# A change to a kernel

A Trainium2 kernel in raw Bass. Each change is traced through the code before it is run; then its result is given, and at the end why.

## The kernel

This version passes the check below. Parts that the changes do not touch are left out, as marked.

~~~python
from contextlib import ExitStack
import numpy as np
import concourse.bass as bass
from concourse import mybir
F32 = mybir.dt.float32
BF16 = mybir.dt.bfloat16
ACT = mybir.ActivationFunctionType
ALU = mybir.AluOpType
ds = bass.ds
P = 128
CM = 64
ROWS = 8
HALF = ROWS // 2
BANK = 512
CREDIT = 3
# ... lines 16 to 18 left out
TAPS = [(0, 0), (0, -1), (0, 1), (-1, 0), (1, 0), (-1, -1), (-1, 1), (1, -1), (1, 1)]
TERM_TAPS = (1, 2)
VECTOR_TAPS = (3, 4, 5, 6)
CHAIN = 1 + len(TERM_TAPS) + len(VECTOR_TAPS)
HOST_COLS = ["mag_b", "mag_gamma", "mag_beta", "mag_mean", "mag_var", "ph_b", "ph_gamma", "ph_beta", "ph_mean", "ph_var",
# ... lines 24 to 30 stand in the diff
def pipelined(eng, count, stages):
    deepest = max(lag for lag, _ in stages)
    def step(t, parity, whole):
        for lag, stage in stages:
            if whole or 0 <= t - lag < count:
                stage(t - lag, (parity - lag) % 2)
    start = min(deepest + 1, count)
    pairs = (count - 1 - start) // 2
    for t in range(start):
        step(t, t % 2, False)
    if pairs >= 2:
        with eng.Fori(0, pairs, 1) as k:
            for u in range(2):
                step(2 * k + (start + u), (start + u) % 2, True)
        start += 2 * pairs
    for t in range(start, count + deepest):
        step(t, t % 2, False)
def build(nc, t, out):
    B, _, S, _ = t["x"].shape
    NB = S // ROWS
    N = S * S
    BLK = ROWS * S
    HC = HALF * S
    SP = S + 2
    NT = BLK // P
    REGION = max(SP * SP, 25 * BLK // 2)
    QUARTER = BLK // 4
    GROUP = HALF * SP
    REP = 4 * GROUP
    scratch = {c: nc.dram_tensor("scratch_" + c, [P, SP * SP], F32).ap() for c in ("cpe1", "dwc", "lepe")}
    def done(i, b):
        return i * NB + (b + (1 + CREDIT))
    def steps(i, b, each, step):
        return i * (NB * each) + (b * each + step)
    def landed(i, b, p):
        return i * (8 * NB) + (b * 8 + (16 - 8 * p))
    ctx = ExitStack()
    with ctx:
# ... lines 69 to 72 left out
        psum = ctx.enter_context(nc.psum_tensor("psum", [P, 8, BANK], F32))
        def pair(bank):
            return psum[:, bank:bank + 2, 0:HC]
        bu_flat = psum[:, 4:6, :].rearrange("p a c -> p (a c)")[:, 0:BLK]
        def rows_of(ap):
            return ap.rearrange("p a (r w) -> p a r w", w=S)
        R = [sb(f"region{k}", [P, REGION]) for k in range(4)]
        def padded(k):
            return R[k][:, 0:SP * SP].rearrange("p (h w) -> p h w", w=SP)
        def flat(k, b):
            return R[k][:, ds(BLK * b, BLK)]
        def prow(k, b, dh=0, dw=0, rows=ROWS, skip=0):
            return padded(k)[:, ds(ROWS * b + (1 + dh + skip), rows), 1 + dw:1 + dw + S]
        work = sb("work", [P, 6 * BLK + 2 * REP])
        def tile(n):
            return work[:, n * BLK:(n + 1) * BLK]
        def region_tile(k, n):
            return R[k][:, n * BLK:(n + 1) * BLK]
        def halves(ap):
            return ap.rearrange("p (a c) -> p a c", a=2)
# ... lines 93 to 95 left out
        def mat(name, cols=P, rows=P, dt=F32):
            names[name] = sb("m_" + name, [rows, cols], dt)
            return names[name]
        ident = mat("ident")
        cen128 = mat("cen128")
        avg128 = mat("avg128")
        headmask = mat("headmask")
# ... lines 103 to 109 stand in the diff
        w_B = [mat(f"w_B{n}") for n in range(2)]
        w_C = [mat(f"w_C{n}") for n in range(2)]
        cen64 = mat("cen64")
        w_l1out = mat("w_l1out")
# ... lines 114 to 122 left out
        w3 = mat("w3", 9 * P, dt=BF16)
# ... lines 124 to 136 left out
        def col(name, n=0, rows=slice(0, P)):
            return cols[rows, at[name] + n:at[name] + n + 1]
        def tap_weight(conv, tap):
            return col("taps", 9 * convs.index(conv) + tap_column(tap))
        def chain_tap(eng, i, conv, n, k, tile_of):
            def stage(b, p):
                tgt = by_row(tile_of(p))
                eng.wait_ge(tap_done[n - 1], tapped(i, b))
                eng.scalar_tensor_tensor(out=tgt, in0=prow(k, b, *TAPS[n]), scalar=tap_weight(conv, TAPS[n]), in1=tgt,
                                         op0=ALU.mult, op1=ALU.add).then_inc(tap_done[n], 1)
# ... lines 147 to 150 left out
        def signal(name, owner):
            s = sem(name)
            block_signals.append((s, owner))
            return s
# ... lines 155 to 161 left out
        l0_high = signal("l0_high", "v")
        l0_mm = signal("l0_mm", "p")
# ... lines 164 to 170 stand in the diff
        b_taps = [signal(f"b_taps{n}", "g" if n == 1 else "v") for n in range(1, 5)]
        b_mm = signal("b_mm", "p")
# ... lines 173 to 187 left out
        d_gate = signal("d_gate", "g")
# ... lines 189 to 211 left out
        image_begun = sem("image_begun")
# ... lines 213 to 238 left out
        rows_seen = sem("rows_seen")
        side_taps = sem("side_taps")
        v_shifted = [sem(f"v_shifted{n}") for n in range(2)]
        g_fc1 = signal("g_fc1", "p")
        g_gelu = signal("g_gelu", "a")
        g_fc2 = signal("g_fc2", "p")
        g_x3 = signal("g_x3", "v")
# ... lines 246 to 253 left out
        g_sign = signal("g_sign", "a")
        h_mm = signal("h_mm", "p")
        h_scale = signal("h_scale", "a")
        h_store = [sem(f"h_store{n}") for n in range(2)]
        borders = sem("borders")
# ... lines 259 to 263 left out
        def credit(eng, owner):
            for s, o in block_signals:
                if o == owner:
                    eng.sem_inc(s, CREDIT * (4 if s is g_fc1 or s is g_gelu else 1))
            for n, s in enumerate(tap_done):
                if owner == ("a" if n == 0 else "g" if n in TERM_TAPS else "v"):
                    eng.sem_inc(s, CREDIT)
        def all_done(eng, i, *signals):
            eng.wait_ge(ready, 1)
            for s in signals:
# ... lines 274 to 280 stand in the diff
        cv2Ts = R[0][0:CM, 640:768]
        xp_r = R[1][0:RANK, 0:4 * P]
        dt_r = R[1][0:RANK, 512:512 + 4 * P]
        bc_r = R[1][0:2, 1024:1024 + 4 * P]
# ... lines 285 to 292 left out
        raw_act = R[3][:, 256:384]
        raw_fc1 = R[3][:, 384:896]
        loads = [
            (ident[:, :], t["c_ident"]), (cen128[:, :], t["c_cen128"]), (avg128[:, :], t["c_avg128"]),
# ... lines 297 to 304 stand in the diff
            (w_q[:, :], t["qk_w"][:, 0:P]), (w_k[:, :], t["qk_w"][:, P:2 * P]),
            (w_out[:, :], t["outproj_w"]), (kb_row, t["kb_row"]), (half_ones, t["c_half"]),
# ... lines 307 to 331 left out
        def following(b):
            return b if isinstance(b, int) and b == NB - 1 else b + 1
        def kcs(p):
            return R[3][:, (2 + 2 * p) * BLK:(4 + 2 * p) * BLK].rearrange("p (n c) -> p n c", n=NT)
        def tok_table(p, which):
            v = region_tile(3, 6 + p).rearrange("p (s n j) -> p s n j", s=2, n=NT)[:, which]
            return v.unsqueeze(3).broadcast_to((P, NT, CM, 2))
        def by_pairs(ap):
            return ap.rearrange("p n (j e) -> p n j e", e=2)
# ... lines 341 to 347 stand in the diff
            v = psum[:, 3 * p:3 * p + 3, :].rearrange("p a c -> p (a c)")[:, 0:NT * 2 * P]
            return v.rearrange("p (n c) -> p n c", c=2 * P)
# ... lines 350 to 358 left out
        high = [R[2][:, 5 * BLK + p * 9 * S:5 * BLK + (p + 1) * 9 * S].rearrange("p (r w) -> p r w", w=S)
# ... lines 360 to 368 left out
        def _(sp):
# ... lines 370 to 372 left out
            for dst, src in late_loads:
                sp.dma_start(dst, src).then_inc(late_loaded, 16)
# ... lines 375 to 385 stand in the diff
                    sp.dma_start(region_tile(3, 6 + p), t["tab_tok"][ds(b, 1), :, :].rearrange("a p n -> (a p) n"))\
                        .then_inc(f1_tab[p], 16)
                def stored_rows(b):
                    return ds(ROWS * SP * b, (ROWS + 2 if isinstance(b, int) and b == NB - 1 else ROWS) * SP)
                def fetch_shifted(conv, b, p, landed_sem):
                    for q in range(4):
                        rows = scratch[conv][:, ds(ROWS * SP * b + 2 * SP * q, GROUP)]
                        sp.dma_start(shifted_rows(p)[32 * q:32 * q + 32, :].rearrange("c (j x) -> c j x", j=4),
                                     rows.rearrange("(j c) x -> c j x", j=4)).then_inc(landed_sem, 16)
                def rows_landed(stored, b, p):
                    if is_first(b):
                        sp.wait_ge(stored[p], landed(i, b, p))
                        sp.sem_inc(rows_seen, 1)
                    if not (isinstance(b, int) and b == NB - 1):
                        sp.wait_ge(stored[1 - p], landed(i, b + 1, 1 - p))
# ... lines 401 to 421 left out
                def store_v(b, p):
                    sp.wait_ge(e2_v, done(i, b))
                    sp.dma_start(scratch["lepe"][:, stored_rows(b)], R[0][:, stored_rows(b)]).then_inc(v_stored, 16)
                def load_shifted(b, p):
                    if is_first(b):
                        sp.wait_ge(e2_conv, done(i, NB - 1))
                        sp.sem_inc(rows_seen, 1)
                    sp.wait_ge(f2_conv, done(i, b - 2))
                    if is_first(b):
                        sp.sem_inc(rows_seen, 1)
                        sp.wait_ge(v_stored, i * (16 * NB) + 16 * NB)
                    fetch_shifted("lepe", b, p, v_shifted[p])
                def load_ch_table(b, p):
                    sp.wait_ge(f2_qc, done(i, b - 2))
# ... lines 436 to 447 stand in the diff
                pipelined(sp, NB, [(0, load_tok_table)])
                for b in range(2):
                    load_shifted(b, b)
                all_done(sp, i, f1_kv)
# ... lines 452 to 465 stand in the diff
                    g.memset(image[:, 1:SP - last, 0:1], 0.0)
                    g.memset(image[:, 1:SP - last, SP - 1:SP], 0.0).then_inc(borders, 1)
                all_done(g, i - 1, *G_ALL)
                g.sem_inc(image_begun, 1)
                clear_frame(padded(3), last=2)
                def first_sum(b, p):
                    g.wait_ge(b_first, done(i, b))
                    g.wait_ge(b_second, done(i, b))
# ... lines 474 to 479 stand in the diff
                        g.wait_ge(c["step"], done(i, b))
                        g.wait_ge(c["bu"], done(i, b - 2))
                        g.tensor_tensor(tile(2 + p), tile(p), flat(2, sweep_block(sweep, b)), ALU.mult)\
                            .then_inc(c["du"], 1)
                    def add_y(b, p):
                        y = flat(3, sweep_block(sweep, b))
                        g.wait_ge(c["hc"], done(i, b))
                        g.tensor_tensor(y, y, tile(4 + p), ALU.add).then_inc(c["y"], 1)
                    if sweep == 0:
                        pipelined(g, NB, [(0, du)])
# ... lines 490 to 498 stand in the diff
                        g.wait_ge(term_done[n], termed(i, b))
                        g.wait_ge(tap_done[n - 1], tapped(i, b))
                        g.tensor_tensor(chain_tile(conv, n, p), chain_tile(conv, n - 1, p), chain_tile(conv, n, p),
                                        ALU.add).then_inc(tap_done[n], 1)
# ... lines 503 to 506 left out
                def ksum(b, p):
# ... lines 508 to 511 left out
                    else:
                        g.wait_ge(f1_ksum, done(i, b - 1))
                        g.tensor_tensor(region_tile(3, 10), region_tile(3, 10), tile(p), ALU.add).then_inc(f1_ksum, 1)
                pipelined(g, NB, [(3, ksum)])
                def turned(b, p):
                    g.wait_ge(f2_phiz, done(i, b))
                    g.wait_ge(f2_tab[p], landed(i, b, p))
                    g.wait_ge(f2_num, done(i, b - 2))
                    g.tensor_tensor(region_tile(3, 4 + p), tile(p), region_tile(3, 2 * p), ALU.mult).then_inc(f2_qc, 1)
                    g.tensor_tensor(region_tile(3, 6 + p), tile(p), region_tile(3, 2 * p + 1), ALU.mult).then_inc(f2_qs, 1)
                def ta(b, p):
                    g.wait_ge(f2_lepe, done(i, b))
                    g.tensor_tensor(tile(2 + p), tile(2 + p), flat(2, b), ALU.mult).then_inc(f2_ta, 1)
                pipelined(g, NB, [(3, ta), (1, turned)])
                taps = [add_term("cpe2", tap) for tap in TERM_TAPS]
# ... lines 527 to 533 stand in the diff
            a.wait_ge(setup_loaded, 16 * len(loads))
            a.wait_ge(setup_vec, 2)
            a.activation(col("root"), col("mag_var"), ACT.Sqrt, bias=col("eps"))
            a.activation(col("root2"), col("ph_var"), ACT.Sqrt, bias=col("eps"))
            a.activation(w3[:, :], w3_T, ACT.Sign)
            a.activation(w3_nat, w3_nat, ACT.Abs, accum_out=col("w3_s"))
# ... lines 540 to 547 stand in the diff
                    a.activation(low_pos[p], low, ACT.Relu, bias=col("mag_o"), scale=col("mag_s"))
                    a.activation(low_neg[p], low, ACT.Relu, bias=col("mag_no"), scale=col("mag_ns"))
# ... lines 550 to 562 stand in the diff
                    turned = R[2][CM:P, 0:N].rearrange("p (w h) -> p h w", h=S)[:, ds(ROWS * b, ROWS), :]
# ... lines 564 to 570 stand in the diff
                            .then_inc(signal_of, 1)
                for p in range(2):
                    a.wait_ge(h_store[p], i * (8 * NB) + 16)
                pipelined(a, NB, [(0, first_terms), (3, silu_u)])
                for sweep in range(2):
                    c = c_sets[sweep]
                    def soft(b, p):
# ... lines 578 to 582 left out
                        a.activation(halves(tile(p)), pair(2 * p), ACT.Abs, bias=col(f"l1_dtb{sweep}")).then_inc(c["abs"], 1)
                        a.wait_ge(c["abs"], done(i, b))
                        a.activation(tile(p), tile(p), ACT.Exp, scale=-1.0).then_inc(c["exp"], 1)
# ... lines 586 to 610 left out
                def first_tap(conv, k, tile_of, free):
                    def stage(b, p):
                        free(b)
                        a.activation(by_row(tile_of(p)), prow(k, b), ACT.Identity, scale=tap_weight(conv, TAPS[0]),
                                     bias=col(conv + "_b")).then_inc(tap_done[0], 1)
# ... lines 616 to 622 left out
                def term(conv, n, k, used):
                    def stage(b, p):
                        if n == TERM_TAPS[-1]:
                            a.wait_ge(used, done(i, b - 2))
                        else:
                            a.wait_ge(tap_done[n + 1], tapped(i, b - 2))
                        a.activation(by_row(chain_tile(conv, n, p)), prow(k, b, *TAPS[n]), ACT.Copy,
                                     scale=tap_weight(conv, TAPS[n])).then_inc(term_done[n], 1)
# ... lines 631 to 640 left out
                def cpe1_centre(b, p):
                    a.wait_ge(d_out, done(i, b))
                    a.wait_ge(e1["t"], done(i, b - 2))
                    a.activation(by_row(tile(p)), prow(0, b), ACT.Identity, scale=tap_weight("cpe1", TAPS[0]),
                                 bias=col("cpe1_b")).then_inc(e1["centre"], 1)
# ... lines 646 to 648 left out
                def silu_act(b, p):
                    a.wait_ge(e2_mm, done(i, b))
                    a.activation(halves(flat(2, b)), pair(2), ACT.Silu, bias=col("act_o")).then_inc(e2_act, 1)
                def silu_v(b, p):
                    a.wait_ge(e2_sum, done(i, b))
                    a.activation(prow(0, b), by_row(tile(2 + p)), ACT.Silu).then_inc(e2_v, 1)
                def dwc_centre(b, p):
                    a.wait_ge(e2_ti, done(i, b))
# ... lines 657 to 663 stand in the diff
                    a.wait_ge(f1_mm, done(i, b - 2))
                    a.activation(by_row(region_tile(3, p)), prow(0, b), ACT.Copy).then_inc(f1_stage, 1)
                def key_exp(b, p):
# ... lines 667 to 671 left out
                    a.activation(by_tile(tile(4 + p)), kin[:, :, P:2 * P], ACT.Copy).then_inc(f1_vT, 1)
# ... lines 673 to 688 left out
                def lepe_centre(b, p):
                    a.wait_ge(f2_lepe, done(i, b - 2))
                    a.activation(by_row(tile(4 + p)), prow(0, b), ACT.Identity, scale=tap_weight("lepe", TAPS[0]),
                                 bias=col("lepe_b")).then_inc(f2_centre, 1)
# ... lines 693 to 697 left out
                def g_root(b, p):
                    a.preload_act_table_set("natural_log_exp_and_others")
                    a.wait_ge(g_var, done(i, b))
                    a.activation(halves(tile(2 + p)), pair(6), ACT.Ln, bias=col("eps")).then_inc(g_log, 1)
                    a.wait_ge(g_log, done(i, b))
                    a.activation(tile(2 + p), tile(2 + p), ACT.Exp, scale=-0.5).then_inc(g_rstd, 1)
                def gelu(j):
                    def stage(b, p):
                        a.wait_ge(g_fc1, steps(i, b, 4, 4 * CREDIT + j + 1))
                        a.activation(halves(tile(4 + j)), pair(0), ACT.Gelu, bias=col("fc1_o", j)).then_inc(g_gelu, 1)
                    return stage
                def sign(b, p):
                    a.wait_ge(g_x3, done(i, b))
                    a.activation(signs()[:, ds(ROWS * b + 1, ROWS), 1:1 + S],
                                 flat(3, b).rearrange("p (r w) -> p r w", w=S), ACT.Sign).then_inc(g_sign, 1)
                all_done(a, i, f2_lepe, f2_ta)
# ... lines 714 to 731 stand in the diff
                pe.matmul(psum[:, 1, P * (k // 2):P * (k // 2) + P], xp_r[:, P * k:P * (k + 1)], dt_r[:, P * k:P * (k + 1)],
# ... lines 733 to 740 stand in the diff
                last = pe.matmul(psum[:, 3, 4 + j:5 + j], raw_fc1[:, P * j:P * (j + 1)], col("n2_b"), start=True, stop=True)
            last.then_inc(setup_pe, 1)
            pe.wait_ge(ready, 1)
            def product(bank, terms):
                for s in range(2):
                    for n, (weights, moving) in enumerate(terms):
                        last = pe.matmul(psum[:, bank + s, 0:HC], weights[:, :], moving(s),
                                         start=(n == 0), stop=(n == len(terms) - 1))
                return last
            def flat_rows(k, b):
                return lambda s: R[k][:, ds(BLK * b + HC * s, HC)]
            def image_rows(k, b, dh=0, dw=0):
                return lambda s: prow(k, b, dh, dw, rows=HALF, skip=HALF * s)
            def static(ap):
                return lambda s: ap[:, HC * s:HC * (s + 1)]
            def shifted_taps(conv, bank, p, fresh):
                rows = shifted_rows(p).rearrange("p (j r w) -> p j r w", j=4, w=SP)
                for dw in range(3):
                    for j in range(4):
                        for s in range(2):
                            c0, half = P * dw + 32 * j, slice(CM * s, CM * s + CM)
# ... lines 762 to 782 stand in the diff
                    product(2 * p, [(dwl1, image_rows(3, b, *scan_tap(5))), (same_half, static(tile(6 + p)))])\
                        .then_inc(b_mm, 1)
                pipelined(pe, NB, [(3, l1_conv)])
                for sweep in range(2):
                    c = c_sets[sweep]
                    def dt(b, p):
                        pe.wait_ge(c["step"], done(i, b - 2))
                        product(2 * p, [(w_dt[sweep], flat_rows(2, sweep_block(sweep, b)))]).then_inc(c["dt"], 1)
# ... lines 791 to 844 left out
                def keys(b, p):
# ... lines 846 to 849 left out
                    for n in range(NT):
                        tokens = region_tile(3, p)[:, P * n:P * (n + 1)]
                        pe.matmul(kin[:, n, 0:P], tokens, w_k[:, :], start=True, stop=True)
                        last = pe.transpose(kin[:, n, P:2 * P], tokens, ident[:, :])
                    last.then_inc(f1_mm, 1)
                def kv_sum(b, p):
# ... lines 856 to 858 left out
                    for n in range(NT):
                        first = isinstance(b, int) and b == 0 and n == 0
                        final = isinstance(b, int) and b == NB - 1 and n == NT - 1
                        last = pe.matmul(psum[:, 6, 0:2 * P], tile(4 + p)[:, P * n:P * (n + 1)], kcs(p)[:, n, :],
# ... lines 863 to 872 left out
                for n in range(NT):
                    last = pe.matmul(psum[:, 6, 300:301], region_tile(3, 10)[:, P * n:P * (n + 1)], col("one"),
# ... lines 875 to 889 left out
                def attend(b, p):
# ... lines 891 to 893 left out
                    for s in range(2):
                        pe.matmul(psum[:, 4 + s, 0:HC], kv[:, :], static(region_tile(3, 4 + p))(s), start=True, stop=False)
                        last = pe.matmul(psum[:, 4 + s, 0:HC], kv_rot[:, :], static(region_tile(3, 6 + p))(s), start=False,
# ... lines 897 to 915 left out
                def up(j):
                    def stage(b, p):
                        if j == 0:
                            pe.wait_ge(g_tn, done(i, b))
                        pe.wait_ge(g_gelu, steps(i, b, 4, 4 * CREDIT + j))
                        product(0, [(fc1[:, P * j:P * (j + 1)], flat_rows(2, b))]).then_inc(g_fc1, 1)
                    return stage
                def down(j):
                    def stage(b, p):
                        if j == 0:
                            pe.wait_ge(g_x3, done(i, b - 1))
                        pe.wait_ge(g_gelu, steps(i, b, 4, 4 * CREDIT + j + 1))
                        for s in range(2):
                            last = pe.matmul(psum[:, 4 + s, 0:HC], fc2[:, P * j:P * (j + 1)], static(tile(4 + j))(s),
                                             start=(j == 0), stop=(j == 3))
                        if j == 3:
                            last.then_inc(g_fc2, 1)
# ... lines 933 to 950 stand in the diff
            count = [0]
            def link(ins):
# ... lines 953 to 976 left out
            v.tensor_scalar(col("nalpha"), col("alpha"), -1.0, None, ALU.mult)
            for n in range(2):
                v.tensor_scalar(col(f"l1_A{n}"), col(f"l1_A{n}"), -1.0, None, ALU.mult)
            v.tensor_scalar(col("w3_s"), col("w3_s"), 1.0 / (9 * P), None, ALU.mult)
# ... lines 981 to 993 left out
            for conv in shifted:
                for dw in range(3):
                    for j in range(4):
                        c0 = P * dw + 32 * j
                        v.tensor_scalar(shifted[conv][:, c0:c0 + 32], shift_mask[:, :], reptaps[conv][:, 3 * j + dw:3 * j + dw + 1],
                                        None, ALU.mult)
            v.tensor_scalar(dwl1[:, :], same_half[:, :], col("l1taps", 5), None, ALU.mult)
            v.tensor_scalar(w_in[:, :], raw_in, col("n1_g"), None, ALU.mult)
# ... lines 1002 to 1023 stand in the diff
                    quads = quad_sum[p].rearrange("p (r w) -> p r w", w=S // 2)
                    wide = low_wide[p].rearrange("p (r w e) -> p r w e", w=S // 2, e=2)
                    wrows = low_wide[p].rearrange("p (r w) -> p r w", w=S)
                    v.wait_ge(x_in[p], landed(i, b, p))
                    v.tensor_tensor(pairs, xr[:, :, 0::2], xr[:, :, 1::2], ALU.add).then_inc(l0_steps, 1)
                    v.wait_ge(l0_steps, steps(i, b, 3, 1))
                    v.tensor_tensor(quads, pairs[:, 0::2, :], pairs[:, 1::2, :], ALU.add).then_inc(l0_steps, 1)
                    v.wait_ge(l0_steps, steps(i, b, 3, 2))
# ... lines 1032 to 1034 left out
                    v.wait_ge(l0_steps, steps(i, b, 3, 3))
                    v.tensor_tensor(high[p][:, 1:1 + ROWS, :].rearrange("p (r e) w -> p r e w", e=2),
                                    xr.rearrange("p (r e) w -> p r e w", e=2),
                                    wrows.unsqueeze(2).broadcast_to((P, HALF, 2, S)), ALU.subtract)
                    v.tensor_tensor(high[p][:, 0, :], xr[:, ROWS - 1, :], wrows[:, HALF - 1, :], ALU.subtract)\
                        .then_inc(l0_high, 1)
# ... lines 1041 to 1046 stand in the diff
                                           op0=ALU.mult, op1=ALU.add).then_inc(l0_join, 1)
                    v.wait_ge(l0_join, steps(i, b, 3, 1))
                    v.tensor_copy(out_low.rearrange("p (r w e) -> p r w e", w=S // 2, e=2),
                                  lows.unsqueeze(3).broadcast_to((P, HALF, S // 2, 2))).then_inc(l0_join, 1)
                    v.wait_ge(l0_join, steps(i, b, 3, 3))
                    v.tensor_tensor(prow(0, b).rearrange("p (r e) w -> p r e w", e=2),
# ... lines 1053 to 1063 stand in the diff
                        v.wait_ge(b_taps[n - 2], done(i, b))
                        if n == 4:
                            v.wait_ge(b_mm, done(i, b - 2))
                        v.scalar_tensor_tensor(out=by_row(tile(6 + p)) if n == 4 else sofar,
                                               in0=prow(3, b, *scan_tap(n)), scalar=col("l1taps", n), in1=sofar,
                                               op0=ALU.mult, op1=ALU.add).then_inc(b_taps[n - 1], 1)
                    return stage
                pipelined(v, NB, [(2, scan_tap_stage(n)) for n in (2, 3, 4)])
                for sweep in range(2):
                    c = c_sets[sweep]
                    edge = BLK - 1 if sweep == 0 else 0
                    def step_size(b, p):
                        v.wait_ge(c["log"], done(i, b))
                        v.wait_ge(c["relu"], done(i, b))
                        v.tensor_tensor(halves(tile(p)), halves(tile(p)), pair(2 * p), ALU.add).then_inc(c["step"], 1)
# ... lines 1079 to 1096 left out
                def rows(b, p):
# ... lines 1098 to 1104 left out
                def residual(b, p):
                    v.wait_ge(d_mm, done(i, b))
                    for s in range(2):
                        x = prow(0, b, rows=HALF, skip=HALF * s)
                        last = v.scalar_tensor_tensor(out=x, in0=pair(6)[:, s].rearrange("p (r w) -> p r w", w=S),
# ... lines 1110 to 1122 left out
                def side_tap(conv, k, acc, n, centre):
                    def stage(b, p):
                        if n == 1:
                            v.wait_ge(centre, done(i, b))
                        else:
                            v.wait_ge(side_taps, sided(i, conv, b, 1))
                        v.scalar_tensor_tensor(out=by_row(tile(acc + p)), in0=prow(k, b, *TAPS[n]),
                                               scalar=tap_weight(conv, TAPS[n]), in1=by_row(tile(acc + p)),
                                               op0=ALU.mult, op1=ALU.add).then_inc(side_taps, 1)
# ... lines 1132 to 1195 left out
                def residual2(b, p):
                    v.wait_ge(f2_out, done(i, b))
                    for s in range(2):
                        x = prow(1, b, rows=HALF, skip=HALF * s)
                        last = v.scalar_tensor_tensor(out=x, in0=pair(6)[:, s].rearrange("p (r w) -> p r w", w=S),
# ... lines 1201 to 1205 left out
                def tap_7(b, p):
                    acc = by_row(chain_tile("cpe2", 2, p))
                    v.wait_ge(tap_done[-1], tapped(i, b))
                    v.scalar_tensor_tensor(out=acc, in0=prow(1, b, *TAPS[7]), scalar=tap_weight("cpe2", TAPS[7]), in1=acc,
                                           op0=ALU.mult, op1=ALU.add).then_inc(g_tap7, 1)
                def tap_8(b, p):
                    v.wait_ge(g_tap7, done(i, b))
                    v.scalar_tensor_tensor(out=by_row(flat(3, b)), in0=prow(1, b, *TAPS[8]),
                                           scalar=tap_weight("cpe2", TAPS[8]), in1=by_row(chain_tile("cpe2", 2, p)),
                                           op0=ALU.mult, op1=ALU.add).then_inc(g_t, 1)
                def g_normalise(b, p):
                    v.wait_ge(g_rstd, done(i, b))
                    v.tensor_tensor(halves(flat(2, b)), halves(tile(2 + p)), pair(2), ALU.mult).then_inc(g_tn, 1)
                def x3(b, p):
                    v.wait_ge(g_fc2, done(i, b))
                    v.scalar_tensor_tensor(out=halves(flat(3, b)), in0=pair(4), scalar=col("fc2_b"),
                                           in1=halves(flat(3, b)), op0=ALU.add, op1=ALU.add).then_inc(g_x3, 1)
# ... lines 1223 to 1228 stand in the diff
    eye = (c == d).astype(f)
    same_half = (c % CM == d % CM).astype(f)
    cen64 = same_half - f(1 / CM)
# ... lines 1232 to 1234 left out
    half = np.zeros((2, P), f)
# ... lines 1236 to 1250 left out
def layout(x):
    g = {k: np.asarray(v) for k, v in x.items()}
    l0 = {k[8:]: v for k, v in g.items() if k.startswith("L0_conv_")}
    l1 = {k[8:]: v for k, v in g.items() if k.startswith("L1_conv_")}
    l2 = {k[8:]: v for k, v in g.items() if k.startswith("L2_conv_")}
    w3 = g["L3_conv_weight"]
# ... lines 1257 to 1299 left out
~~~

## The check

Each version is built for the chip and then run in the instruction-level simulator with its race detector on. The run must end, and the outputs must be finite and agree with the reference within bounds. A version can fail by a data race, a semaphore race, a deadlock, NaN or inf, wrong values, a read of memory that it has not written, or a refusal by the build. The simulator fills memory that was never written with NaN and refuses most reads of bytes that still belong to an earlier tile.

## Change 1, to the kernel above

~~~diff
--- before.py
+++ after.py
@@ -24,7 +24,7 @@
              "alpha", "l1_dtb0", "l1_dtb1", "l1_A0", "l1_A1", "l1_gb", "l1_scale", "l1_cb", "l1_cv1b", "cv2_b",
              "cpe1_b", "n1_g", "n1_b", "in_b", "act_b", "dwc_b", "q_b", "lepe_b", "out_b", "cpe2_b", "n2_g", "n2_b",
              "fc2_b", "fc1_b", "taps", "l1taps", "l1_D"]
-CHIP_COLS = ["fc1_o", "mag_s", "mag_o", "mag_ns", "mag_no", "ph_s", "ph_o", "ph_ns", "ph_no", "nalpha", "xc_b", "z_b",
+CHIP_COLS = ["fc1_o", "mag_s", "mag_o", "mag_ns", "mag_no", "ph_s", "ph_o", "ph_ns", "ph_no", "nalpha", "xz_b",
              "in_o", "act_o", "q_b1", "q_nb", "w3_s", "spare", "zero", "one", "eps", "tiny", "Dsum", "root", "root2"]
 def tap_column(tap):
     return 3 * (tap[0] + 1) + tap[1] + 1
@@ -103,7 +103,7 @@
         rot = mat("rot")
         rotT = mat("rotT")
         ph_a, ph_b, magT = mat("ph_a"), mat("ph_b"), mat("magT")
-        w_xc, w_z = mat("w_xc"), mat("w_z")
+        w_xz = mat("w_xz")
         same_half = mat("same_half")
         dwl1 = mat("dwl1")
         w_dt = [mat(f"w_dt{n}") for n in range(2)]
@@ -164,7 +164,6 @@
         l0_relu = signal("l0_relu", "a")
         l0_out = signal("l0_out", "v")
         a_mm = signal("a_mm", "p")
-        a_xc = signal("a_xc", "v")
         a_act = signal("a_act", "a")
         b_first = signal("b_first", "a")
         b_second = signal("b_second", "a")
@@ -274,7 +273,7 @@
                 k = 4 if s is g_fc1 or s is g_gelu else 1
                 eng.wait_ge(s, i * (NB * k) + (NB + CREDIT) * k)
         G_ALL = (g_fc1, g_gelu, g_fc2, g_x3, g_sign)
-        rhs_l1 = R[0][0:CM, 0:4 * CM]
+        rhs_l1 = R[0][0:CM, 0:2 * CM]
         cv1 = R[0][0:CM, 256:384]
         opj2 = R[0][0:CM, 384:512]
         cv2T = R[0][0:CM, 512:640]
@@ -297,8 +296,7 @@
             (headmask[:, :], t["c_headmask"]), (rot[:, :], t["c_rot"]), (rotT[:, :], t["c_rotT"]),
             (cen64[:, :], t["c_cen64"]), (same_half[:, :], t["c_e2"]),
             (ph_a[:, :], t["ph_aT"]), (ph_b[:, :], t["ph_bT"]), (magT[:, :], t["magT"]),
-            (rhs_l1[:, 0:64], t["inprojT"][:, 0:64]), (rhs_l1[:, 64:128], t["inprojT"][:, 0:64]),
-            (rhs_l1[:, 128:192], t["inprojT"][:, 64:128]), (rhs_l1[:, 192:256], t["inprojT"][:, 64:128]),
+            (rhs_l1, t["inprojT"]),
             (cv1, t["cv1_w"]), (opj2[:, 0:64], t["out_proj"]), (opj2[:, 64:128], t["out_proj"]), (cv2T, t["cv2T"]),
             (raw_in, t["inproj_w"]), (raw_act, t["actproj_w"]), (raw_fc1, t["fc1_w"]),
             (fc2[:, :].rearrange("p (j o) -> p j o", j=4), t["fc2_w"].rearrange("(j p) o -> p j o", p=P)),
@@ -341,7 +339,7 @@
         def by_tile(ap):
             return ap.rearrange("p (n c) -> p n c", n=NT)
         def signs():
-            return R[1][:, :].bitcast(BF16)[:, 0:SP * SP].rearrange("p (h w) -> p h w", w=SP)
+            return R[0][:, :].bitcast(BF16)[:, SP * SP:2 * SP * SP].rearrange("p (h w) -> p h w", w=SP)
         def pad_rows(k, b, parts, up=0):
             return padded(k)[parts, ds(ROWS * b + (1 - up), ROWS), 1:1 + S].rearrange("p (a r) w -> p a r w", a=2)
         def token_psum(p):
@@ -375,11 +373,26 @@
             for p in range(2):
                 sp.sem_inc(h_store[p], 16)
             sp.wait_ge(ready, 1)
-            with sp.Fori(0, B, 1) as i:
-                def load_x(b, p):
-                    sp.wait_ge(l0_high, done(i, b - 2))
+            def load_x(i):
+                def stage(b, p):
+                    if isinstance(b, int) and b < 2:
+                        if not isinstance(i, int):
+                            sp.wait_ge(g_fc1, steps(i - 1, b, 4, 4 * CREDIT + 4))
+                    else:
+                        if isinstance(b, int) and b == 2:
+                            all_done(sp, i - 1, *G_ALL)
+                            sp.sem_inc(rows_seen, 1)
+                        sp.wait_ge(l0_high, done(i, b - 2))
                     sp.dma_start(x_tile[p], t["x"][ds(i, 1), :, ds(ROWS * b, ROWS), :]
                                  .rearrange("a c h w -> (a c) (h w)")).then_inc(x_in[p], 16)
+                return stage
+            def store(i):
+                def stage(b, p):
+                    sp.wait_ge(h_scale, done(i, b))
+                    sp.dma_start(out[ds(i, 1), :, ds(ROWS * b, ROWS), :].rearrange("a c h w -> (a c) (h w)"),
+                                 tile(p)).then_inc(h_store[p], 16)
+                return stage
+            def middle(i):
                 def load_tok_table(b, p):
                     sp.wait_ge(f1_kc, done(i, b - 2))
                     sp.wait_ge(f1_ks, done(i, b - 2))
@@ -436,12 +449,6 @@
                     sp.wait_ge(f2_qs, done(i, b - 2))
                     sp.dma_start(R[3][:, 2 * p * BLK:(2 * p + 2) * BLK],
                                  t["tab_ch"][ds(b, 1), :, :].rearrange("a p n -> (a p) n")).then_inc(f2_tab[p], 16)
-                def store(b, p):
-                    sp.wait_ge(h_scale, done(i, b))
-                    sp.dma_start(out[ds(i, 1), :, ds(ROWS * b, ROWS), :].rearrange("a c h w -> (a c) (h w)"),
-                                 tile(p)).then_inc(h_store[p], 16)
-                all_done(sp, i - 1, *G_ALL)
-                pipelined(sp, NB, [(0, load_x)])
                 pipelined(sp, NB, [(2, load_x_shifted), (0, store_x)])
                 pipelined(sp, NB, [(2, load_ti_shifted), (0, store_ti)])
                 pipelined(sp, NB, [(0, store_v)])
@@ -452,14 +459,19 @@
                 for b in range(2):
                     load_ch_table(b, b)
                 pipelined(sp, NB - 2, [(0, lambda b, p: load_ch_table(b + 2, p)), (0, lambda b, p: load_shifted(b + 2, p))])
-                pipelined(sp, NB, [(0, store)])
+            pipelined(sp, NB, [(0, load_x(0))])
+            with sp.Fori(0, B - 1, 1) as i:
+                middle(i)
+                pipelined(sp, NB, [(0, load_x(i + 1)), (1, store(i))])
+            middle(B - 1)
+            pipelined(sp, NB, [(0, store(B - 1))])
             for p in range(2):
                 sp.wait_ge(h_store[p], 16 + B * NB // 2 * 16)
         @block.gpsimd
         def _(g):
             credit(g, "g")
             g.wait_ge(ready, 1)
-            with g.Fori(0, B, 1) as i:
+            def middle(i):
                 def clear_frame(image, last=1):
                     g.memset(image[:, 0:1, :], 0.0)
                     g.memset(image[:, SP - last:SP, :], 0.0)
@@ -474,6 +486,9 @@
                     g.wait_ge(b_taps[3], done(i, b - 2))
                     g.tensor_tensor(tile(4 + p), tile(p), tile(2 + p), ALU.add).then_inc(b_taps[0], 1)
                 pipelined(g, NB, [(1, first_sum)])
+                all_done(g, i - 1, h_mm)
+                g.sem_inc(image_begun, 1)
+                clear_frame(padded(0))
                 for sweep in range(2):
                     c = c_sets[sweep]
                     def du(b, p):
@@ -490,9 +505,8 @@
                     else:
                         pipelined(g, NB, [(2, add_y), (0, du)])
                 def gate(b, p):
-                    z = flat(1, b)[0:CM]
                     g.wait_ge(d_norm, done(i, b))
-                    g.tensor_tensor(z, tile(2 + p)[0:CM], z, ALU.mult).then_inc(d_gate, 1)
+                    g.tensor_tensor(flat(1, b)[0:CM], tile(2 + p)[CM:P], flat(1, b)[CM:P], ALU.mult).then_inc(d_gate, 1)
                 pipelined(g, NB, [(0, gate)])
                 def add_term(conv, n):
                     def stage(b, p):
@@ -527,7 +541,8 @@
                 pipelined(g, NB, [(0, tap) for tap in taps])
                 all_done(g, i, g_t)
                 clear_frame(signs())
-                clear_frame(padded(0))
+            with g.Fori(0, B, 1) as i:
+                middle(i)
         @block.scalar
         def _(a):
             credit(a, "a")
@@ -540,8 +555,8 @@
             a.activation(col("l1_A0"), col("l1_A0"), ACT.Exp)
             a.activation(col("l1_A1"), col("l1_A1"), ACT.Exp).then_inc(setup_act, 1)
             a.wait_ge(ready, 1)
-            with a.Fori(0, B, 1) as i:
-                def relus(b, p):
+            def relus(i):
+                def stage(b, p):
                     a.wait_ge(l0_mm, done(i, b))
                     a.wait_ge(l0_out, done(i, b - 2))
                     low = psum[:, 2, 0:QUARTER]
@@ -550,13 +565,23 @@
                     a.activation(halves(hs_pos[p]), pair(0), ACT.Relu, bias=col("ph_o"), scale=col("ph_s"))
                     a.activation(halves(hs_neg[p]), pair(0), ACT.Relu, bias=col("ph_no"), scale=col("ph_ns"))\
                         .then_inc(l0_relu, 1)
-                def silu_z(b, p):
+                return stage
+            def silu_z(i):
+                def stage(b, p):
                     a.wait_ge(a_mm, done(i, b))
-                    a.activation(pad_rows(3, b, slice(CM, P), up=1), rows_of(pair(3))[CM:P], ACT.Identity,
-                                 bias=col("xc_b", rows=slice(CM, P)))
-                    a.activation(halves(flat(1, b)), pair(5), ACT.Silu, bias=col("z_b")).then_inc(a_act, 1)
-                a.wait_ge(borders, i * 5 + 1)
-                pipelined(a, NB, [(3, silu_z), (0, relus)])
+                    for half, up in ((slice(0, CM), 0), (slice(CM, P), 1)):
+                        a.activation(pad_rows(3, b, half, up=up), rows_of(pair(3))[0:CM], ACT.Identity,
+                                     bias=col("xz_b", rows=slice(0, CM)))
+                    a.activation(halves(flat(1, b)[CM:P]), pair(3)[CM:P], ACT.Silu, bias=col("xz_b", rows=slice(CM, P)))\
+                        .then_inc(a_act, 1)
+                return stage
+            def scale_out(i, bank):
+                def stage(b, p):
+                    a.wait_ge(h_mm, done(i, b))
+                    a.wait_ge(h_store[p], landed(i, b, p))
+                    a.activation(halves(tile(p)), pair(bank(p)), ACT.Copy, scale=col("w3_s")).then_inc(h_scale, 1)
+                return stage
+            def middle(i):
                 def silu_u(b, p):
                     a.wait_ge(b_mm, done(i, b))
                     a.activation(halves(flat(2, b)[0:CM]), pair(2 * p)[0:CM], ACT.Silu, bias=col("l1_cb", rows=slice(0, CM)))
@@ -564,7 +589,7 @@
                     a.activation(turned.rearrange("p (a r) w -> p a r w", a=2), rows_of(pair(2 * p))[CM:P], ACT.Silu,
                                  bias=col("l1_cb", rows=slice(CM, P))).then_inc(b_act, 1)
                 def first_terms(b, p):
-                    a.wait_ge(a_xc, done(i, following(b)))
+                    a.wait_ge(a_act, done(i, following(b)))
                     a.wait_ge(b_taps[0], done(i, b - 2))
                     for n, signal_of in enumerate((b_first, b_second)):
                         a.activation(by_row(tile(2 * n + p)), prow(3, b, *scan_tap(n)), ACT.Copy, scale=col("l1taps", n))\
@@ -657,7 +682,7 @@
                     a.wait_ge(e2_sum, done(i, b - 2))
                     a.activation(by_row(tile(p)), prow(3, b), ACT.Identity, scale=tap_weight("dwc", TAPS[0]),
                                  bias=col("dwc_b")).then_inc(e2_centre, 1)
-                a.wait_ge(borders, i * 5 + 3)
+                a.wait_ge(borders, i * 5 + 4)
                 pipelined(a, NB, [(0, silu_act), (5, dwc_centre), (7, silu_v)])
                 def stage(b, p):
                     a.wait_ge(e2_v, done(i, b))
@@ -714,18 +739,21 @@
                 tap, first, second = terms("cpe2", 1, 0, f2_t2, g_t)
                 pipelined(a, NB, [(4, gelu(0)), tap, (6, sign), (4, gelu(1)), first, second, (4, gelu(2)), (3, g_root),
                                   (4, gelu(3)), (2, g_squares)])
-                def scale_out(b, p):
-                    a.wait_ge(h_mm, done(i, b))
-                    a.wait_ge(h_store[p], landed(i, b, p))
-                    a.activation(halves(tile(p)), pair(2 * p), ACT.Copy, scale=col("w3_s")).then_inc(h_scale, 1)
-                pipelined(a, NB, [(0, scale_out)])
+            a.wait_ge(borders, 1)
+            pipelined(a, NB, [(3, silu_z(0)), (0, relus(0))])
+            with a.Fori(0, B - 1, 1) as i:
+                middle(i)
+                a.wait_ge(borders, i * 5 + 6)
+                pipelined(a, NB, [(3, silu_z(i + 1)), (0, relus(i + 1)), (0, scale_out(i, lambda p: 5))])
+            middle(B - 1)
+            pipelined(a, NB, [(0, scale_out(B - 1, lambda p: 5 * p))])
         @block.tensor
         def _(pe):
             credit(pe, "p")
             pe.wait_ge(setup_vec, 3)
             pe.wait_ge(setup_loaded, 16 * len(loads))
             pe.wait_ge(late_loaded, 16 * len(late_loads))
-            pe.matmul(psum[:, 0, 0:256], cv1, rhs_l1, start=True, stop=True)
+            pe.matmul(psum[:, 0, 0:128], cv1, rhs_l1, start=True, stop=True)
             pe.matmul(psum[:, 0, 256:384], opj2, cv2Ts, start=True, stop=True)
             pe.matmul(psum[:, 0, 384:512], ones_row, kb_row, start=True, stop=True)
             for k in range(4):
@@ -733,8 +761,7 @@
                           start=(k % 2 == 0), stop=(k % 2 == 1))
             for k in range(4):
                 pe.matmul(psum[:, 2, P * k:P * (k + 1)], bc_r[:, P * k:P * (k + 1)], half_ones, start=True, stop=True)
-            pe.matmul(psum[:, 3, 0:1], rhs_l1[:, 0:P], col("l1_cv1b", rows=slice(0, CM)), start=True, stop=True)
-            pe.matmul(psum[:, 3, 1:2], rhs_l1[:, P:2 * P], col("l1_cv1b", rows=slice(0, CM)), start=True, stop=True)
+            pe.matmul(psum[:, 3, 0:1], rhs_l1, col("l1_cv1b", rows=slice(0, CM)), start=True, stop=True)
             pe.matmul(psum[:, 3, 2:3], raw_in, col("n1_b"), start=True, stop=True)
             pe.matmul(psum[:, 3, 3:4], raw_act, col("n1_b"), start=True, stop=True)
             for j in range(4):
@@ -762,21 +789,34 @@
                             last = pe.matmul(psum[32 * j:32 * j + 32, bank + s, 0:HC], shifted[conv][half, c0:c0 + 32],
                                              rows[half, j, :, dw:dw + S], start=(fresh and dw == 0), stop=(dw == 2))
                 return last
-            with pe.Fori(0, B, 1) as i:
-                def l0(b, p):
+            def l0(i):
+                def stage(b, p):
                     pe.wait_ge(l0_high, done(i, b))
                     pe.wait_ge(l0_relu, done(i, b - 1))
                     product(0, [(ph_a, lambda s: high[p][:, 1 + HALF * s:1 + HALF * (s + 1), :]),
-                                    (ph_b, lambda s: high[p][:, HALF * s:HALF * (s + 1), :])])
+                                (ph_b, lambda s: high[p][:, HALF * s:HALF * (s + 1), :])])
                     pe.matmul(psum[:, 2, 0:QUARTER], magT[:, :], low_wide[p][:, 0::2], start=True, stop=True)\
                         .then_inc(l0_mm, 1)
-                def xz(b, p):
+                return stage
+            def xz(i):
+                def stage(b, p):
                     pe.wait_ge(l0_out, done(i, b))
-                    pe.wait_ge(a_xc, done(i, b - 1))
                     pe.wait_ge(a_act, done(i, b - 1))
-                    product(3, [(w_xc, image_rows(0, b))])
-                    product(5, [(w_z, image_rows(0, b))]).then_inc(a_mm, 1)
-                pipelined(pe, NB, [(3, xz), (0, l0)])
+                    product(3, [(w_xz, image_rows(0, b))]).then_inc(a_mm, 1)
+                return stage
+            def l3(i, bank, lag):
+                def stage(b, p):
+                    pe.wait_ge(g_sign, done(i, following(b)))
+                    pe.wait_ge(h_scale, done(i, b - lag))
+                    for s in range(2):
+                        for n, (dh, dw) in enumerate(TAPS):
+                            k = tap_column((dh, dw))
+                            last = pe.matmul(psum[:, bank(p) + s, 0:HC], w3[:, P * k:P * (k + 1)],
+                                             signs()[:, ds(ROWS * b + (1 + dh + HALF * s), HALF), 1 + dw:1 + dw + S],
+                                             start=(n == 0), stop=(n == 8))
+                    last.then_inc(h_mm, 1)
+                return stage
+            def middle(i):
                 def l1_conv(b, p):
                     pe.wait_ge(b_act, done(i, b - 2))
                     pe.wait_ge(b_taps[3], done(i, b))
@@ -933,18 +973,16 @@
                     return stage
                 pipelined(pe, NB, [(4, up(0)), (5, down(3)), (4, up(1)), (4, down(0)), (4, up(2)), (4, down(1)),
                                    (3, g_variance), (4, up(3)), (4, down(2)), (2, g_centre)])
-                def l3(b, p):
-                    pe.wait_ge(g_sign, done(i, following(b)))
-                    pe.wait_ge(h_scale, done(i, b - 2))
-                    for s in range(2):
-                        for n, (dh, dw) in enumerate(TAPS):
-                            k = tap_column((dh, dw))
-                            last = pe.matmul(psum[:, 2 * p + s, 0:HC], w3[:, P * k:P * (k + 1)],
-                                             signs()[:, ds(ROWS * b + (1 + dh + HALF * s), HALF), 1 + dw:1 + dw + S],
-                                             start=(n == 0), stop=(n == 8))
-                    last.then_inc(h_mm, 1)
-                pe.wait_ge(borders, i * 5 + 4)
-                pipelined(pe, NB, [(0, l3)])
+            pipelined(pe, NB, [(3, xz(0)), (0, l0(0))])
+            with pe.Fori(0, B - 1, 1) as i:
+                middle(i)
+                all_done(pe, i, g_x3)
+                pe.wait_ge(borders, i * 5 + 5)
+                pipelined(pe, NB, [(3, xz(i + 1)), (0, l0(i + 1)), (0, l3(i, lambda p: 5, 1))])
+            middle(B - 1)
+            all_done(pe, B - 1, g_x3)
+            pe.wait_ge(borders, (B - 1) * 5 + 5)
+            pipelined(pe, NB, [(0, l3(B - 1, lambda p: 5 * p, 2))])
         @block.vector
         def _(v):
             credit(v, "v")
@@ -1002,22 +1040,20 @@
             v.tensor_scalar(w_act[:, :], raw_act, col("n1_g"), None, ALU.mult)
             v.tensor_scalar(fc1[:, :], raw_fc1, col("n2_g"), None, ALU.mult)
             v.wait_ge(setup_pe, 1)
-            v.tensor_copy(w_xc[:, :], psum[:, 0, 0:128])
-            v.tensor_copy(w_z[:, :], psum[:, 0, 128:256])
+            v.tensor_copy(w_xz[:, :], psum[:, 0, 0:128])
             v.tensor_scalar(w_l1out[:, :], psum[:, 0, 256:384], col("l1_gb"), None, ALU.mult)
             v.tensor_copy(kbias[:, :], psum[:, 0, 384:512])
             for n in range(2):
                 v.tensor_copy(w_dt[n][:, :], psum[:, 1, P * n:P * (n + 1)])
                 v.tensor_copy(w_B[n][:, :], psum[:, 2, 2 * P * n:2 * P * n + P])
                 v.tensor_copy(w_C[n][:, :], psum[:, 2, 2 * P * n + P:2 * P * (n + 1)])
-            v.tensor_copy(col("xc_b"), psum[:, 3, 0:1])
-            v.tensor_copy(col("z_b"), psum[:, 3, 1:2])
+            v.tensor_copy(col("xz_b"), psum[:, 3, 0:1])
             v.tensor_tensor(col("in_o"), psum[:, 3, 2:3], col("in_b"), ALU.add)
             v.tensor_tensor(col("act_o"), psum[:, 3, 3:4], col("act_b"), ALU.add)
             v.tensor_tensor(cols[:, at["fc1_o"]:at["fc1_o"] + 4], psum[:, 3, 4:8], cols[:, at["fc1_b"]:at["fc1_b"] + 4], ALU.add)
             link(v.memset(R[0][:, :], 0.0))
             v.sem_inc(ready, 1)
-            with v.Fori(0, B, 1) as i:
+            def begin(i, over):
                 def split(b, p):
                     xr = x_tile[p].rearrange("p (r w) -> p r w", w=S)
                     pairs = pair_sum[p].rearrange("p (r w) -> p r w", w=S // 2)
@@ -1041,6 +1077,8 @@
                 def join(b, p):
                     lows = low_pos[p].rearrange("p (r w) -> p r w", w=S // 2)
                     v.wait_ge(l0_relu, done(i, b))
+                    if over:
+                        v.wait_ge(h_mm, done(i - 1, b))
                     v.scalar_tensor_tensor(out=low_pos[p], in0=low_neg[p], scalar=col("nalpha"), in1=low_pos[p],
                                            op0=ALU.mult, op1=ALU.add).then_inc(l0_join, 1)
                     v.scalar_tensor_tensor(out=hs_pos[p], in0=hs_neg[p], scalar=col("nalpha"), in1=hs_pos[p],
@@ -1053,11 +1091,8 @@
                                     hs_pos[p].rearrange("p (r e w) -> p r e w", e=2, w=S),
                                     out_low.rearrange("p (r w) -> p r w", w=S).unsqueeze(2).broadcast_to((P, HALF, 2, S)),
                                     ALU.add).then_inc(l0_out, 1)
-                def xc(b, p):
-                    v.wait_ge(a_mm, done(i, b))
-                    v.tensor_scalar(pad_rows(3, b, slice(0, CM)), rows_of(pair(3))[0:CM],
-                                    col("xc_b", rows=slice(0, CM)), None, ALU.add).then_inc(a_xc, 1)
-                pipelined(v, NB, [(4, xc), (0, split), (2, join)])
+                pipelined(v, NB, [(0, split), (2, join)])
+            def middle(i):
                 def scan_tap_stage(n):
                     def stage(b, p):
                         sofar = by_row(tile(4 + p))
@@ -1223,6 +1258,11 @@
                 taps = [chain_tap(v, i, "cpe2", tap, 1, lambda p: chain_tile("cpe2", 2, p)) for tap in VECTOR_TAPS]
                 pipelined(v, NB, [(1, taps[0]), (1, taps[1]), (5, x3), (1, taps[2]), (1, taps[3]), (1, tap_7), (1, tap_8),
                                   (3, g_normalise)])
+            begin(0, False)
+            with v.Fori(0, B - 1, 1) as i:
+                middle(i)
+                begin(i + 1, True)
+            middle(B - 1)
 def constants(S):
     f = np.float32
     c, d = np.arange(P)[:, None], np.arange(P)[None, :]
~~~

### Trace

1. Hunks in order.
 - `xc_b`/`z_b` become `xz_b`; `w_xc`/`w_z` become `w_xz`; `a_xc` is removed.
 - `rhs_l1` shrinks to 128 columns with one load.
 - `signs()` moves from `R[1]` to bf16 elements SP*SP..2*SP*SP of `R[0]`.
 - SP: `load_x(i)` and `store(i)` become factories; image i+1's loads run beside image i's stores.
 - GpSimd: `clear_frame(padded(0))` moves after `first_sum`, behind `h_mm`; `gate` reads partitions 64..127.
 - ScalarE: `silu_z` writes both padded halves and z; scale-out overlaps; the dwc border wait goes 3 to 4.
 - TensorE: one `xz` product in banks 3,4; `l3` in banks 5,6 beside `l0`/`xz`; the last image uses `5 * p`.
 - VectorE: `join` waits on `h_mm`; begin/middle are peeled.

2. Shape. S is not printed. Three full banks in `token_psum` and the near tie of SP*SP with 25*BLK/2 point to S=96: NB=12, BLK=768, SP=98, REGION=9604, HC=384. That value is used below. `signs()` ends at bf16 element 19208, exactly 2*9604, so it is in bounds.

3. Does image i+1's `join` overwrite signs that `l3` still needs? Signs row r starts at fp32 word 4802+49r. `join(b)` writes rows 8b+1..8b+8, ending below word (8b+9)*98. It waits `h_mm` `done(i - 1, b)`, so the remaining `l3` reads start at row 8b+8.
 - b=0: writes end below 882, reads start at 5194.
 - b=5: 4802 against 7154.
 - b=10: 8722 against 9114.
 - b=11: no read remains.
 The `h_mm` wait closes this with room.

4. Does `sign` overwrite live data in `R[0]`? Its last printed readers are `lepe_centre` (ScalarE, before sign in FIFO) and the lepe taps. `all_done(a, i, f2_lepe, f2_ta)` precedes the G pipeline, and `sign` also waits `g_x3`. `store_v` completion was already awaited through `v_stored`. Closed.

5. Frames. The border increments are padded(3)=1, padded(0)=2, then signs last at 5. ScalarE's next-image wait is `i * 5 + 6` = 5(i+1)+1; TensorE waits `i * 5 + 5`; the dwc wait moves 3 to 4 with the inserted increment. These agree. The two middle clears and any other border wait are in omitted lines. `clear_frame(padded(0))` follows `all_done(g, i - 1, h_mm)`, so no signs read remains; image 0 asks for CREDIT=3, which exists. It touches no interior word. The sweep signals and `d_gate` later on the FIFO GpSimd queue lead on to `d_mm` and `d_out` before cpe1's `side_tap` reads the frame.

6. Can the merged stage deadlock? At step t TensorE runs xz(t-3), l0(t), l3(t); ScalarE runs silu_z(t-3), relus(t), scale_out(t); VectorE runs split(t), join(t-2); SP runs load_x(t), store(t-1).
 - t=0: split needs x_in, l0 needs split, relus needs l0, l3 needs sign(1) and prior scale credit.
 - t=2: join(0) needs h_mm(0) and relu(0), both from step 0; relus(2) needs l0_out(0).
 - t=3: xz(0) needs l0_out(0).
 - t=11: scale_out needs store(9), in SP step 10; xz(8) needs act(7).
 Every dependence goes to an earlier step or an earlier engine position. GpSimd clears padded(3) after G_ALL and does not need `h_mm` first. Closed.

7. `load_x` under `pipelined`. In the merged call deepest=1, start=2, pairs=4, so trip b=2 is `2 * k + 2`, not an int. The branch `b == 2` with `all_done` is never taken. Does that expose anything? That trip still waits `l0_high` for split(0), and VectorE reached split only after x3(11), which follows every `down` and therefore every `up`. The x tile reused is the one split(0) released. For b=0 the wait is 48i+16, exactly 12 credits plus four `up` increments; for b=1 it is 48i+20. In the stand-alone load start=1; b=1 asks `l0_high` for 3, which is credit. The definition of `x_tile` is omitted; printed waits show no conflict.

8. R[2] and R[3] reuse. `high` lies in R[2] from 5*768 to 5568. split follows x3(11), hence all `up` reads. `silu_z` writes R[1] and R[3] only after l0_out; cpe2's VectorE taps precede that, and the borders wait, whose count GpSimd raises after G_ALL, covers its ScalarE terms and sign and gates the frame. The low and hs tiles are defined in omitted lines.

9. PSUM. l0 holds banks 0,1,2, xz 3,4, l3 5,6: disjoint. Bank 5 is single, and `h_scale` `done(i, b - 1)` frees it. Before the stage `all_done(pe, i, g_x3)` covers x3's bank 4,5 reads; gelu precedes down; g_root and g_normalise feed up. xz(b) waits a_act(b-1), after all three reads of 3,4. Last image: b=0 banks 0,1; b=1 banks 5,6; b=2 waits scale 0. No pair of engines meets in a bank.

10. Output tiles. scale_out(t) waits `h_store` for store t-2: b=0 needs 96i+16, b=2 96i+32. The next image's `first_terms` writes tiles 0,1 only after ScalarE waits `i * (8 * NB) + 16`, all earlier stores. Closed.

11. New weights. `cv1` [64,128] times `rhs_l1` [64,128] gives columns 0:64 xc, 64:128 z. The bias matmul gives `xz_b` in that order. silu_z reads psum 0:64 for both xc copies with bias 0:64, and z from 64:128. The 64-partition shift is a start-partition change through dim 0. `first_terms` waits `a_act` for b+1, after both row copies; VectorE taps follow through b_first and b_taps.

12. `gate`. z is now only in partitions 64..127, and the read matches. Does `tile(2 + p)[CM:P]` hold the same normalised value as the lower half? `cen64 = same_half - 1/CM` duplicates all 128 outputs, which supports it; the normalising lines are omitted. Both inputs share a start quadrant, all in SBUF, legal for GpSimd. The output 0:64 meets no earlier reader in printed code.

13. Weighing. The unreachable `all_done` is harmless by step 7. The riskiest access is join writing over signs, closed by `v.wait_ge(h_mm, done(i - 1, b))`. Residual risk lies in omitted tile definitions and the upper half of d_norm. The forecast is a pass.

Verdict before the run: it passes the check (chance of passing: 77 in 100).

### Result

The version passed the check.

## Why change 1 passed

A near version failed with a data race:

~~~text
PsumBankConflict: PSUM bank conflict (core 0): PE WRITE(psum) and the earlier DVE READ(psum) both use PSUM bank 5, partitions 0-31, and nothing orders them: the earlier instruction is DVE instruction #2609 and engine PE is only synchronized with DVE instructions through #2608.
[cut]
~~~

From that version to this one:

~~~diff
--- before.py
+++ after.py
@@ -977,7 +977,9 @@
             with pe.Fori(0, B - 1, 1) as i:
                 middle(i)
+                all_done(pe, i, g_x3)
                 pe.wait_ge(borders, i * 5 + 5)
                 pipelined(pe, NB, [(3, xz(i + 1)), (0, l0(i + 1)), (0, l3(i, lambda p: 5, 1))])
             middle(B - 1)
+            all_done(pe, B - 1, g_x3)
             pe.wait_ge(borders, (B - 1) * 5 + 5)
             pipelined(pe, NB, [(0, l3(B - 1, lambda p: 5 * p, 2))])
~~~

The easiest place to break is PSUM bank 5 at the handover from the MLP to `l3`. `x3` reads `pair(4)`, banks 4 and 5. TensorE's own waits stop one block short: `down` waits `pe.wait_ge(g_x3, done(i, b - 1))`, so the last block proves only the read before the last. `l3` waits `g_sign` for `following(b)`, which for the first blocks says nothing about the last `x3`. It then writes bank 5, through `lambda p: 5`, or `5 * p` in the last image.

`all_done(pe, i, g_x3)` and `all_done(pe, B - 1, g_x3)` make TensorE wait for every `x3` first. The near version lacks only these two lines. Its message gives a TensorE write and a VectorE read of bank 5, synchronized through #2608 and not #2609. `x3` has the largest lag, 5, so its last two blocks end that VectorE pipeline back to back: #2608 and #2609 are likely those two. The failing write is likely in the last image. In the loop `l0` first waits `l0_high`, raised after the last `x3` in VectorE's queue.

The message supplies the rule, an unordered pair of engines in one bank. The Trainium skill's PSUM page says such a pair, if simultaneous, collides per bank and quadrant on trn2; the chip was not run.

The trace in hindsight. The forecast was right. Step 9 decided it: it cites `all_done(pe, i, g_x3)` as the cover for the reads of banks 4 and 5, one of the two lines the near version lacked. For the last image, where the failing write likely lies, step 9 names no such wait; there `all_done(pe, B - 1, g_x3)` is the cover. Step 13 ranks `join` over signs as riskier, although step 3's word counts, recomputed, leave room in every trip tested.



Step 2's S=96 is a guess from the slice sizes, and steps 3, 6, 7, 8 and 10 take numbers from it. Steps 5, 7, 8 and 12 lean on left-out lines: the middle frame clears, `x_tile`, the low and hs tiles, and the normalising before `d_norm`. The pass settles these doubts for the simulator only, as it does the unreachable `all_done` in `load_x`.

To carry over. When a later matmul stage is moved to another PSUM bank, check that TensorE waits for the last block's read of that bank by another engine; a wait on block b - 1 inside the earlier pipeline leaves the final read uncovered.
